# A change to a kernel

A Trainium2 kernel in raw Bass. Each change is traced through the code before it is run; then its result is given, and at the end why.

## The inputs

From the reference program:

~~~python
kernel_name = 'mk_vit_tower_postln_d2_tok_img768_r4_590d81'
~~~

The reference program's inputs, by name, type and shape:

~~~text
x: float32 [32, 96, 96, 3]
L0_tok_W_proj: float32 [768, 192]
L0_tok_b_proj: float32 [192]
L0_tok_cls_token: float32 [1, 1, 192]
L0_tok_pos_embedding: float32 [37, 192]
L0_attn_U_Q: float32 [96, 192]
L0_attn_V_Q: float32 [192, 96]
L0_attn_U_K: float32 [96, 192]
L0_attn_V_K: float32 [192, 96]
L0_attn_U_V: float32 [96, 192]
L0_attn_V_V: float32 [192, 96]
L0_attn_bias_q: float32 [192]
L0_attn_bias_k: float32 [192]
L0_attn_bias_v: float32 [192]
L0_attn_M_U: float32 [16, 64]
L0_attn_M_V: float32 [64, 16]
L0_ffn_slots: float32 [64, 192]
L0_ffn_scale: float32 [64]
L0_ffn_fc1_weight: float32 [64, 192, 768]
L0_ffn_fc1_bias: float32 [64, 768]
L0_ffn_fc2_weight: float32 [64, 768, 192]
L0_ffn_fc2_bias: float32 [64, 192]
L0_ffn_norm_weight: float32 [192]
L1_attn_Wq: float32 [192, 384]
L1_attn_Wk: float32 [192, 384]
L1_attn_Wv: float32 [192, 192]
L1_attn_lambda_p: float32 [12, 1, 1]
L1_attn_Wo: float32 [192, 192]
L1_attn_bo: float32 [192]
L1_ffn_P: float32 [8, 192, 16]
L1_ffn_C: float32 [8, 64, 16]
L1_ffn_W1: float32 [8, 64, 16, 32]
L1_ffn_b1: float32 [8, 64, 32]
L1_ffn_W2: float32 [8, 64, 32, 16]
L1_ffn_b2: float32 [8, 64, 16]
L1_ffn_G1: float32 [128, 64]
L1_ffn_g1b: float32 [64]
L1_ffn_G2: float32 [64, 192]
L1_ffn_g2b: float32 [192]
~~~

## The kernel

This version passes the check below. Parts that the changes do not touch are left out, as marked.

~~~python
from contextlib import ExitStack
import concourse.bass as bass
from concourse import mybir
B, T, D = 32, 37, 192
NPATCH = T - 1
PD = 768
PC = PD // 128
NH, HD = 12, 16
HH = NH // 2
FH = D // 2
R0 = 96
RM = 64
SLOTS = 64
# ... lines 14 to 16 left out
QP = 4
QB = 2 * QP
QUADS = PAIRS // QP
QT = QB * T
ROWS = 64 + T
GS = 4
GROUPS = SLOTS // GS
TOK = B * T
SEG, SR, SM, SH, SK, SG = 8, 16, 64, 32, 4, 64
CH = SM * SH // 128
TC = 396
TP = 3 * TC
TT = 10
TZ = TT * 128
PARTS = 3
# ... lines 32 to 35 left out
WORK = 12400
def tower(nc, io):
# ... lines 38 to 42 left out
    ds = bass.ds
    def spread(ap, axis, n):
        ap = ap.unsqueeze(axis)
        shape = list(ap.shape)
        shape[axis] = n
        return ap.to_broadcast(shape)
    def nth(step, per, n):
        return step * per + n
    def settle(eng, s, value):
        eng.wait_ge(s, value)
        eng.sem_inc(s_settled, 1)
    with ExitStack() as ctx:
# ... lines 55 to 60 left out
        TALL, SHORT = GS * HID, GS * HID // 2
        FC2 = HC * GS * D
        KH, ZW = 2 * QB * HH * T, SEG * TP // 2
        W1_WORDS = SEG * SM * SH // 2
        W1_AT = PARTS * 4 * TZ // 2 + ZW + 2 * 128 + 2 * SG + D
        early = sb("early", [128, PC * QB * T + PC * D + KH + 2 * SLOTS * B])
        stream = sb("stream", [128, W1_AT + W1_WORDS])
        def tenant(home, rows, at, shape, dt=f32):
            n = 1
            for x in shape:
                n *= x
            words = n // (2 if dt == bf16 else 1)
            ap = home[0:rows, at:at + words]
            if dt != f32:
                ap = ap.bitcast(dt)
            names = "abcde"[:len(shape)]
            kw = {c: x for c, x in zip(names, shape)}
            return ap.rearrange(f"p ({' '.join(names)}) -> p {' '.join(names)}", **kw)
        class Tenants:
            def __init__(self, home, at=0):
                self.home, self.at = home, at
            def __call__(self, shape, dt=f32):
                ap = tenant(self.home, shape[0], self.at, shape[1:], dt)
# ... lines 84 to 86 left out
                self.at += n // (2 if dt == bf16 else 1)
                assert self.at <= self.home.shape[1], (self.at, self.home.shape)
                return ap
        patches = tenant(early, 128, 0, [PC, QB, T])
# ... lines 91 to 97 stand in the diff
        fc2 = tenant(stream, 128, 2 * (TALL + SHORT), [2, HC, GS, D])
        fc1_b = tenant(stream, GS, 2 * (TALL + SHORT + FC2), [2, HID])
        k_heads1 = tenant(stream, FH, 12 * D, [2, 2, QB, HH, T])
        w1s = tenant(stream, ZR, W1_AT, [SEG, SM * SH], bf16)
# ... lines 102 to 106 left out
        gate_parts = tenant(stream, 128, 0, [PARTS, 4, TZ], bf16)
        zs = tenant(stream, ZR, PARTS * 4 * TZ // 2, [SEG, TP], bf16)
        ws = tenant(early, PARTS * 32, 0, [2 * SEG, TP], bf16)
# ... lines 110 to 117 left out
        prep = Tenants(early, PC * QB * T + PC * D + KH)
# ... lines 119 to 129 left out
        middle = sb("middle", [128, PARTS * 4 * 64 + SM // 8 * 64])
# ... lines 131 to 139 left out
        slots = prep([SLOTS, D])
        slot_scale = sb("slot_scale", [SLOTS, 1])
        slot_n = sb("slot_n", [SLOTS, 4])
        slot_dir = prep([SLOTS, D])
        slots_t = sb("slots_t", [FH, 2, SLOTS])
        slot_sel = sb("slot_sel", [GS, 128])
# ... lines 146 to 149 left out
        work = sb("work", [128, WORK])
        w = Tenants(work)
        v_blk = w([128, QB, HH, 2 * (HD + 1)])
# ... lines 153 to 166 left out
        shared = w.at
        H_STRIDE = 64
        h_t = w([FH, 2, QB, H_STRIDE])
        q_t = w([FH, 2, 2, QB * T])
        sq = attn2
        shifted = w([128, 2, NH, T])
        probs_t = w([128, 2, HH, ROWS])
        tok_t = w([FH, QP, 2, ROWS])
# ... lines 175 to 181 stand in the diff
        dw2 = r([128, QP, T])
        disp = r([128, QP, SLOTS])
        ce = r([128, QP, SLOTS])
        de = r([128, QP, T])
        cw = sb("cw", [128, QP, 2 * SLOTS])
        w = Tenants(work, shared)
        tall_ring = w([128, 2, GS * B])
        short_ring = w([128, 2, GS * B])
# ... lines 190 to 192 left out
        moe_end = w.at
        w = Tenants(work)
        w2 = w([128, CH, SEG, 32])
        unit_at = w.at
        act_out = w([128, 4, 416])
        gated = w([128, 8, 416])
        unit_end = w.at
        z = w([128, TZ])
        mlp_out = w([128, 2, 416])
        left_a = w([128, SEG * SM])
        gate_t = w([128, SEG * SM])
# ... lines 204 to 207 left out
        w = Tenants(work, unit_at)
        z_parts = w([128, PARTS, TP], bf16)
        z_left = tenant(work, 128, unit_end + TZ, [TP])
        scored_b = w([128, 2, SEG, SM + SK])
        gate_e_b = w([128, SEG * SM])
        gate_b = w([128, SEG * SM])
        left_b = w([128, SEG * SM])
# ... lines 215 to 217 left out
        gate_sum_b = w([128, 2, SEG])
        assert w.at <= unit_end
        w = Tenants(early)
        scored_c = w([128, 2, SEG, SM + SK])
        gate_e_c = w([128, SEG * SM])
        gate_c = w([128, SEG * SM])
        left_c = w([128, SEG * SM])
        top8_c = w([128, SEG, 8])
        top4_c = w([128, SEG, 8])
        top_e_c = w([128, SEG, SK])
        gate_sum_c = w([128, 2, SEG])
        scored = [tenant(rowc[:, :, :].rearrange("p a d -> p (a d)"), 128, 0, [2, SEG, SM + SK]), scored_b, scored_c]
        gate_e = [tenant(cw[:, :, :].rearrange("p j s -> p (j s)"), 128, 0, [SEG * SM]), gate_e_b, gate_e_c]
        gate = [tenant(early, 128, SEG * TP + SEG * SM, [SEG * SM]), gate_b, gate_c]
        gate_left = [left_a, left_b, left_c]
        top8, top4 = [top8_a, top8_b, top8_c], [top4_a, top4_b, top4_c]
        top_e, gate_sum = [top_e_a, top_e_b, top_e_c], [gate_sum_a, gate_sum_b, gate_sum_c]
        w = Tenants(early)
        y2 = w([128, PAIRS, D])
        x3_t = w([FH, 2, B, T])
        comb_r = w([128, QP, ROWS])
        P = ctx.enter_context(nc.psum_tensor("P", [128, 8, 512], f32))
# ... lines 240 to 251 left out
        s_consts = sem("s_consts_set")
# ... lines 253 to 265 left out
        s_xp = sem("s_xn_pairs")
# ... lines 267 to 286 left out
        def pe_turn(pe, L, it, src, ready, per, past=0):
            for j in range(QP):
                pe.wait_ge(ready, nth(it, per, past * per + j + 1))
                for kc in range(2):
                    at = ((j % 2) * 2 + kc) * 128
# ... lines 292 to 295 left out
        def take_turned(eng, copy, L, it, g, dst):
            eng.wait_ge(L["h_turned"], nth(it, 2, g + 1))
            src = P[0:FH, 4 + g, :].rearrange("p (j k e r) -> p j k e r", j=2, k=2, e=2)
            for j in range(2):
                copy(dst[:, :, 4 * g + 2 * j:4 * g + 2 * j + 2, 0:T], src[:, j, :, :, 0:T]).then_inc(L["h_t"], 1)
        def pe_qk(pe, L, it, which, w_q, w_k):
            pe.wait_ge(L["h_t"], nth(it, QP, QP))
            for m in which:
                for w, at, made in ((w_q, 4 * m, "q_made"), (w_k, 4 * m + 2, "k_made")):
                    for mc in range(2):
# ... lines 306 to 308 left out
                        mm.then_inc(L[made], 1)
# ... lines 310 to 366 left out
        def pe_attention(pe, L, it, maps, k_heads, after_first=None, before_turn=None, beside_mix=None):
# ... lines 368 to 403 left out
        def dve_v(dve, L, it, maps, bias):
            for half in range(2):
                dve.wait_ge(L["v_made"], nth(it, 2, half + 1))
                for e in range(2):
                    rows = slice(64 * e, 64 * e + T)
                    src = P[rows, v_bank(maps) + half, 0:4 * FH].rearrange("p (b h d) -> p b h d", b=4, d=HD)
                    dst = v_blk[rows, 4 * half:4 * half + 4, :, e * (HD + 1):e * (HD + 1) + HD]
# ... lines 411 to 416 left out
        def dve_softmax(dve, L, it, maps, u):
# ... lines 418 to 423 left out
            dve.tensor_tensor(shifted[0:ROWS, u % 2, :, :], src, spread(row_max[0:ROWS, u % 2, :], 2, T),
                              ALU.subtract).then_inc(L["shifted"], 1)
# ... lines 426 to 435 left out
        def act_attention(act, L, it, maps, after_first=None):
# ... lines 437 to 444 left out
        def dve_norm(dve, L, it, maps, u):
# ... lines 446 to 461 left out
            dve.tensor_tensor(out, o[:, :, 0:HD], spread(by, 2, HD), ALU.mult).then_inc(L["normed"], 1)
            if m:
                dve.wait_ge(L["normed"], nth(it, U, u + 1))
                dve.tensor_tensor(attn[0:ROWS, j, :], attn[0:ROWS, j, :], attn2[0:ROWS, j % 2, :],
                                  ALU.subtract).then_inc(L["mapped"], 1)
        def dve_attention(dve, L, it, maps, between=None):
# ... lines 468 to 475 left out
        def pe_turn_rows(pe, it, src, ready, turned, bank):
            for j in range(QP):
                pe.wait_ge(ready, nth(it, QP, j + 1))
                for kc in range(2):
                    at = ((j % 2) * 2 + kc) * ROWS
# ... lines 481 to 499 left out
        def ln_scale(dve, L, it, src, dst):
            dve.wait_ge(L["rstd"], nth(it, 1, 1))
            for j in range(QP):
                dve.tensor_scalar(dst[0:ROWS, j, :], src[0:ROWS, j, :], mv[0:ROWS, j, 0:1], rstd[0:ROWS, j:j + 1],
                                  ALU.subtract, ALU.mult).then_inc(L["h_out"], 1)
# ... lines 505 to 558 left out
        s_zc = sem("s_z_taken")
        s_zp = sem("s_z_split_steps")
# ... lines 561 to 576 left out
        s_g0 = sem("s_gate_first_part")
        s_g1 = sem("s_gate_second_part")
        s_g2 = sem("s_gate_third_part")
        s_gl = sem("s_gate_rest")
        s_ws = sem("s_gate_parts_stacked")
# ... lines 582 to 604 left out
        def moe_sync(sp):
# ... lines 606 to 609 left out
            def gather(groups, at, to):
                for u in range(2):
                    sp.wait_ge(s_yd[u], 16 + 16 * (groups // 2))
                for e in range(2):
                    sp.dma_start(y2[64 * e + at:64 * e + to, :, :],
                                 y_dram.rearrange("s (p e) d -> e s p d", e=2)[e, at:to]).then_inc(s_y2, 16)
# ... lines 616 to 624 left out
            for dst, name in ((w_q1, "w_q1"), (w_k1, "w_k1"), (w_v1, "w_v1"), (w_o1, "w_o1")):
                sp.dma_start(dst, io[name]).then_inc(s_late, 16)
# ... lines 627 to 630 left out
            for dst, name in ((z_proj, "z_proj"), (out1_w, "out1_w"), (out2_w, "out2_w"),
                              (score_w, "score_w")):
                sp.dma_start(dst, io[name]).then_inc(s_late2, 16)
            sp.wait_ge(s_split_out, 16 * 5)
            w1v = w1_dram.rearrange("n (s r) c -> n r s c", r=SR)
            for k, part in enumerate((0, 0, 0, 1, 1, 2)):
                sp.dma_start(w1s[SR * k:SR * (k + 1), :, :], w1v[part]).then_inc(s_w1s, 16)
            b1v = b1_dram.rearrange("n (o s a) c -> n o s (a c)", o=1, s=SEG)
            for part in range(PARTS):
                sp.dma_start(w1s[6 * SR + part:6 * SR + part + 1, :, :], b1v[part]).then_inc(s_w1s, 16)
        def moe_pe(pe):
            def first(it, u):
# ... lines 643 to 648 left out
                for n in range(2):
                    for j in range(GS):
                        pe.matmul(P[32 * j:32 * j + B, 2 * u + n, 0:HID // 2], tall_ring[:, u, B * j:B * (j + 1)],
                                  fc1_tall[:, u, j, n * (HID // 2):(n + 1) * (HID // 2)],
                                  start=False, stop=False, skip_group_check=True)
                pe.wait_ge(s_fc1_short[u], nth(it, 16, 16))
                for n in range(2):
                    for j in range(GS):
                        mm = pe.matmul(P[32 * j:32 * j + B, 2 * u + n, 0:HID // 2], short_ring[:, u, B * j:B * (j + 1)],
                                       fc1_short[:, u, j % 2, n * (HID // 2):(n + 1) * (HID // 2)],
                                       start=False, stop=True, skip_group_check=True)
                mm.then_inc(s_hid, 1)
            def second(it, u):
# ... lines 662 to 667 left out
                pe.matmul(P[:, 6 + u, 0:D], slot_sel[:, :], fc2_b[:, u, :],
                          start=True, stop=False, skip_group_check=True)
                pe.wait_ge(s_ht, nth(it, 2, u + 1))
                for c in range(HC):
                    for j in range(GS):
                        mm = pe.matmul(P[32 * j:32 * j + B, 6 + u, 0:D], hidden_t[:, u, c, B * j:B * (j + 1)],
                                       fc2[:, u, c, j, :], start=False, stop=(c == HC - 1), skip_group_check=True)
# ... lines 675 to 684 left out
        def moe_act(act):
            act.wait_ge(s_yt, 2 + 2 * QUADS)
            def stage(it, u):
                act.copy(tall_ring[:, u, :],
# ... lines 689 to 695 stand in the diff
                act.activation(hidden[:, u, :, :], P[:, 2 * u:2 * u + 2, 0:HID // 2], ACT.Gelu).then_inc(s_act, 1)
            stage(0, 0)
            stage(0, 1)
# ... lines 699 to 713 left out
        def split_pool(pool):
            def parts(rows, cols, out, base):
                src, left = split_in[0:rows, 0:cols], split_left[0:rows, 0:cols]
                pool.tensor_copy(out[:, 0, :], src).then_inc(s_split, 1)
                pool.wait_ge(s_split, base + 1)
                pool.tensor_tensor(left, src, out[:, 0, :], ALU.subtract).then_inc(s_split, 1)
# ... lines 720 to 722 left out
                pool.tensor_tensor(out[:, 2, :], left, out[:, 1, :], ALU.subtract).then_inc(s_split, 1)
# ... lines 724 to 740 left out
            for n in range(2):
                pool.dma_start(split_in[0:PARTS * 32, :], io["gate_sel"][:, n]).then_inc(s_split_in, 16)
                pool.wait_ge(s_split_in, 16 * (7 + n))
                pool.tensor_copy(gate_sel[:, 4 * n:4 * n + 4, :].rearrange("p c m -> p (c m)"),
                                 split_in[0:PARTS * 32, :]).then_inc(s_split, 1)
# ... lines 746 to 752 left out
        def l1_pe(pe):
            def combine(quad, j):
                pe.wait_ge(s_cr, nth(quad, 1, 1))
                pe.matmul(P[0:ROWS, 2 + j % 2, MIX:MIX + D], comb_r[:, j, :],
                          y2[:, ds(quad * QP + j, 1), :].rearrange("p a d -> p (a d)"),
                          start=True, stop=True, skip_group_check=True).then_inc(s_mix, 1)
            def turn_x3(quad):
                for j in range(QP):
                    pe.wait_ge(LO["h_out"], nth(quad, QP, j + 1))
                    for kc in range(2):
                        at = ((j % 2) * 2 + kc) * 128
# ... lines 764 to 798 left out
        def l1_dve(dve):
            def combined(quad, j):
                dve.wait_ge(s_mix, nth(quad, QP, j + 1))
                dve.tensor_tensor(xn[0:ROWS, j:j + 1, :], P[0:ROWS, 2 + j % 2, MIX:MIX + D].unsqueeze(1),
                                  h1_all[0:ROWS, ds(quad * QP + j, 1), :], ALU.add).then_inc(L0["resid"], 1)
# ... lines 804 to 843 left out
        def take_x3(eng, copy, quad, g):
            eng.wait_ge(LO["h_turned"], nth(quad, 2, g + 1))
            src = P[0:FH, 4 + g, :].rearrange("p (j k e r) -> p j k e r", j=2, k=2, e=2)
            for j in range(2):
                copy(x3_t[:, :, ds(quad * QB + (4 * g + 2 * j), 2), :], src[:, j, :, :, 0:T]).then_inc(LO["h_t"], 1)
# ... lines 849 to 862 left out
        def l1_pool(pool):
            def stage(quad):
                pool.tensor_copy(comb_r[:, :, :], combine_all[:, ds(quad * QP, QP), :]).then_inc(s_cr, 1)
            def step(it, first, last):
# ... lines 867 to 872 left out
                pool.tensor_tensor(h3_all[0:ROWS, ds(it * QP, QP), :], h_out[0:ROWS, :, :],
                                   spread(rowc[0:ROWS, 5, :], 1, QP), ALU.add).then_inc(s_h3, 1)
# ... lines 875 to 882 left out
        def prep_pe(pe):
# ... lines 884 to 899 left out
            for kc in range(2):
                pe.transpose(P[0:FH, 5, kc * SLOTS:(kc + 1) * SLOTS], slot_dir[:, kc * FH:(kc + 1) * FH],
                             ident[0:SLOTS, 0:SLOTS])
# ... lines 903 to 905 left out
        def prep_dve(dve):
            dve.memset(P[:, :, :], 0.0).then_inc(s_psum0, 1)
            dve.memset(negh[:, :], -0.5).then_inc(s_consts, 1)
# ... lines 909 to 915 stand in the diff
            dve.wait_ge(s_small, SMALL)
            dve.tensor_reduce(pair_rows[:, :], ident[:, :].rearrange("p (q a) -> p a q", a=2), AX,
                              ALU.add).then_inc(s_prep_misc, 1)
            dve.tensor_tensor(embed_add[:, :], rowc[:, 0, :], rowc[:, 1, :], ALU.add).then_inc(s_prep_misc, 1)
            dve.tensor_tensor(bias_km[:, :, :], spread(bias_qk[:, 1, :], 2, HH), spread(hmask[:, :], 1, 2),
# ... lines 921 to 937 left out
            dve.tensor_copy(embed_add_t[:, :, :], P[0:FH, 5, 128:128 + 2 * T].rearrange("p (k t) -> p k t", k=2)).then_inc(s_prep_misc, 1)
            dve.memset(h_t[:, :, :, :], 0.0).then_inc(s_prep_misc, 1)
            dve.tensor_copy(slots_t[:, :, :], P[0:FH, 5, 0:2 * SLOTS].rearrange("p (k s) -> p k s", k=2)).then_inc(s_prep_misc, 1)
# ... lines 941 to 947 stand in the diff
        def embed(pe, q):
            pe.wait_ge(s_patches, 16 * (q + 1))
            for mc in range(2):
                embed_half(pe, q, mc)
        def embed_half(pe, q, mc):
            for c in range(PC):
                mm = pe.matmul(P[0:FH, embed_bank(q, mc), 0:QT], w_patch[:, c, mc * FH:(mc + 1) * FH],
                               patches[:, c, :, :], start=(c == 0), stop=(c == PC - 1))
            mm.then_inc(s_emb, 1)
        def embed_bank(q, mc):
# ... lines 958 to 964 stand in the diff
                    pe.wait_ge(L0["normed"], QP * q)
                pe_qk(pe, L0, q, (0,), w_q0, w_k0)
                if q >= 1:
# ... lines 968 to 978 left out
            def tok_rows(q):
                for j in range(QP):
                    pe.wait_ge(s_tok, QP * q + j + 1)
                    for kc in range(2):
                        at = ((j % 2) * 2 + kc) * ROWS
                        mm = pe.transpose(P[0:FH, 3 + 3 * (j // 2), at:at + ROWS], tok[0:ROWS, j, kc * FH:(kc + 1) * FH],
# ... lines 985 to 987 left out
            def logits(q):
                for j in range(QP):
                    pe.wait_ge(s_tokt, 2 * q + j // 2 + 1)
                    for kc in range(2):
# ... lines 992 to 1003 stand in the diff
                for j in range(QP):
                    for e in range(2):
                        r = slice(64 * e, 64 * e + SLOTS)
                        mm = pe.matmul(P[64 * e:64 * e + T, 3, j * SLOTS:(j + 1) * SLOTS], dw[r, j, :], ident[r, r],
                                       start=True, stop=True, skip_group_check=True)
# ... lines 1009 to 1012 left out
            def slot_inputs(q):
                pe.wait_ge(s_dt, q + 1)
                pe.wait_ge(s_xp, q + 1)
# ... lines 1016 to 1018 left out
                for e in range(2):
                    rows = slice(64 * e, 64 * e + T)
                    for j in range(QP):
# ... lines 1022 to 1032 stand in the diff
                    pe.wait_ge(s_patches, 16 * (q + 1))
                    pe.wait_ge(L0["v_ready"], 4 * q)
                    if q >= 2:
                        pe.wait_ge(s_tokt, 2 * (q - 1))
# ... lines 1037 to 1079 left out
            return row.rearrange("t (r k) -> t k r", k=2)
        def by_half(row):
            return row.rearrange("t (k r) -> t k r", k=2)
# ... lines 1083 to 1089 stand in the diff
        def h_first(q):
            return h1_all[:, q * QP:(q + 1) * QP, :]
        def l0_dve(dve):
            dve.wait_ge(s_prep_misc, PREP_MISC)
            def embedded(q, mc):
# ... lines 1095 to 1098 left out
                dve.tensor_tensor(h_t[:, mc, :, 0:T], P[0:FH, embed_bank(q, mc), 0:QT].rearrange("p (b t) -> p b t", t=T),
                                  spread(embed_add_t[:, mc, :], 1, QB), ALU.add).then_inc(L0["h_t"], 2)
# ... lines 1101 to 1103 left out
            def shares(q):
                lg = P[0:ROWS, 7, 0:QP * SLOTS].rearrange("p (j s) -> p j s", j=QP)
                lt = P[:, 7, QP * SLOTS:QP * SLOTS + QP * T].rearrange("p (j t) -> p j t", j=QP)
                dve.wait_ge(s_lg, q + 1)
                dve.wait_ge(s_lt, q + 1)
                dve.tensor_reduce(rmx[0:ROWS, 0, :], lg, AX, ALU.max).then_inc(s_cd, 1)
                dve.tensor_reduce(rmx[:, 3, :], lt, AX, ALU.max).then_inc(s_cd, 1)
                dve.wait_ge(s_cd, 11 * q + 1)
                dve.tensor_tensor(cw2[0:ROWS, :, :], lg, spread(rmx[0:ROWS, 0, :], 2, SLOTS), ALU.subtract).then_inc(s_cd, 1)
                dve.wait_ge(s_cd, 11 * q + 2)
                dve.tensor_tensor(dw2[:, :, :], lt, spread(rmx[:, 3, :], 2, T), ALU.subtract).then_inc(s_cd, 1)
            def weights(q):
# ... lines 1116 to 1132 left out
                dve.tensor_tensor(dw[:, :, :], de[:, :, :], spread(rmx[:, 5, :], 2, T), ALU.mult).then_inc(s_cd, 1)
            def dispatch(q):
# ... lines 1135 to 1137 left out
                dve.tensor_copy(disp[0:ROWS, :, :], P[0:ROWS, 3, 0:QP * SLOTS].rearrange("p (j s) -> p j s", j=QP)).then_inc(s_dt, 1)
            def mixed(q, j):
# ... lines 1140 to 1152 left out
                dve.scalar_tensor_tensor(crossed(x[0:ROWS, j, :]), by_half(attn[0:ROWS, j, :]), mv[0:ROWS, j, 0:1],
                                         by_half(rowc[0:ROWS, 2, :]), ALU.subtract, ALU.mult).then_inc(s_xw, 1)
# ... lines 1155 to 1174 left out
            for q in range(QUADS):
# ... lines 1176 to 1179 left out
                if q:
                    shares(q - 1)
# ... lines 1182 to 1197 left out
            shares(QUADS - 1)
            weights(QUADS - 1)
            dispatch(QUADS - 1)
            dve.wait_ge(s_y, 2 * QUADS - 1)
# ... lines 1202 to 1208 stand in the diff
                    act.wait_ge(L0["h_turned"], 2 * q + g + 1)
                    act.copy(h_first(q)[0:ROWS, 2 * g:2 * g + 2, :].rearrange("p j d -> p (j d)"),
                             P[0:ROWS, 4 + g, 0:2 * D]).then_inc(s_hin, 1)
            def rows(q):
                for g in range(2):
                    act.wait_ge(s_tokp, 2 * q + g + 1)
                    act.copy(tok_t[:, 2 * g:2 * g + 2, :, :].rearrange("p j k t -> p (j k t)"),
# ... lines 1216 to 1221 left out
            def combine_rows(q):
                act.wait_ge(s_cp, q + 1)
                act.copy(combine_all[:, q * QP:(q + 1) * QP, :],
                         P[:, 7, 0:QP * ROWS].rearrange("p (j t) -> p j t", j=QP)).then_inc(s_ct, 1)
            def slot_rows(q):
                if q + 1 < QUADS:
                    act.wait_ge(s_y, 2 * q + 1)
                    take_y(act.copy, q, 0)
                act.wait_ge(s_y, 2 * q + 2)
                take_y(act.copy, q, 1)
            front(0)
            for q in range(QUADS):
                act_exp(act, L0, q, 1, 0)
                if q:
                    rows(q - 1)
# ... lines 1237 to 1250 left out
            rows(QUADS - 1)
# ... lines 1252 to 1254 left out
        def l0_pool(pool):
            for q in range(QUADS):
# ... lines 1257 to 1262 left out
                pool.tensor_tensor(norms[0:ROWS, 2:4, :], norms[0:ROWS, 0:2, :], spread(negh[0:ROWS, :], 1, 2),
# ... lines 1264 to 1273 left out
                for j in range(QP):
                    pool.tensor_scalar(h1_all[0:ROWS, q * QP + j, :], attn[0:ROWS, j, :], mv[0:ROWS, j, 0:1],
                                       norms[0:ROWS, 2, j:j + 1], ALU.subtract, ALU.mult).then_inc(L0["h_out"], 1)
# ... lines 1277 to 1284 stand in the diff
            sp.sem_inc(s_yt, 2)
            sp.sem_inc(LO["h_t"], QP)
            for u in range(2):
                sp.sem_inc(s_yd[u], 16)
            for dst, name in SMALL_LOADS:
                sp.dma_start(dst[:], io[name]).then_inc(s_small, 16)
            moe_sync_first(sp)
            for q in range(1, QUADS):
# ... lines 1293 to 1299 stand in the diff
        AHEAD = 2
        STACKED = 16 * 4 * PARTS
        FIRST = 3
        WIDE = [384, 384, 416]
        FROM = [0, 384, 768]
        def part_of(c):
            return slice(FROM[c], FROM[c] + WIDE[c])
        PRODUCTS = [(0, 0), (0, 1), (1, 0), (0, 2), (1, 1), (2, 0)]
        BEGINS = {3: 0, 4: 24, 5: 74, 6: 98, 7: NU + 18, 8: NU + 42, 9: NU + 74}
        def beside(n, at):
            for t, begin in BEGINS.items():
                if n == begin + at:
                    return t
        def kit(t):
            return t if t < FIRST else 0
        def score_bank(t):
            return 3 + t if t < FIRST else gate_bank(t)
        def gate_bank(t):
            return (6, 7, 3)[t] if t < FIRST else 7 if t in (3, 4, 7, 8) else 6
        def mlp_sync(sp):
# ... lines 1320 to 1322 left out
            sp.wait_ge(s_zp, SPLIT)
            sp.dma_start(z_dram.rearrange("n p t -> p n t"), z_parts[:, :, :]).then_inc(s_zd, 16)
            sp.wait_ge(s_zd, 16)
            zv = z_dram.rearrange("n (s r) t -> n r s t", r=SR)
            for k, part in enumerate((0, 1, 2, 0, 1, 0)):
                sp.dma_start(zs[SR * k:SR * (k + 1), :, :], zv[part]).then_inc(s_zs, 16)
            for n in range(3):
# ... lines 1330 to 1342 stand in the diff
            pe.wait_ge(LO["h_t"], QP + QP * QUADS)
            pe.wait_ge(s_late2, 16 * 4)
            for n, (at, cols) in enumerate(CHUNKS):
                for kc in range(2):
                    mm = pe.matmul(P[:, n, 0:cols], z_proj[:, kc, :],
                                   x3_t[:, kc, :, :].rearrange("p b t -> p (b t)")[:, at:at + cols],
                                   start=(kc == 0), stop=(kc == 1))
                mm.then_inc(s_z, 1)
            def scores(t):
                if t < FIRST:
                    pe.wait_ge(s_zc, min(3, -(-(t + 1) * 128 // TC)))
                elif t in (4, 6, 8):
                    pe.wait_ge(s_gq, t - FIRST)
# ... lines 1356 to 1369 left out
            def hidden_rows(n):
# ... lines 1371 to 1374 left out
                pe.matmul(P[:, n % 3, 0:WIDE[c]], w1s[:, seg, (hh * (CH // 2) + i) * 128:(hh * (CH // 2) + i + 1) * 128],
                          zs[:, seg, part_of(c)], start=True, stop=True).then_inc(s_u1, 1)
            def gate_rows(n):
                c, sq, hh, i, j = UNITS[n]
                if n % NU == 0:
                    pe.wait_ge(s_ws, (c + 1) * STACKED)
# ... lines 1381 to 1395 left out
            def expert_out(n):
# ... lines 1397 to 1399 left out
                pe.matmul(P[32 * j:32 * j + 32, 6 + sq, 0:WIDE[c]], w2[:, hh * (CH // 2) + i, seg, :], gated[:, n % 8, 0:WIDE[c]],
                          start=False, stop=(hh == 1 and i == CH // 2 - 1), skip_group_check=True).then_inc(s_u2, 1)
# ... lines 1402 to 1437 left out
        def mlp_act(act):
            act.wait_ge(LO["h_out"], QP * QUADS)
            for n, (at, cols) in enumerate(CHUNKS):
                act.wait_ge(s_z, n + 1)
                act.copy(z[:, at:at + cols], P[:, n, 0:cols]).then_inc(s_zc, 1)
            act.wait_ge(s_h3, QUADS)
            act.wait_ge(s_zb, 1)
            def take_scores(t):
                act.wait_ge(s_sc, t + 1)
                if t >= FIRST:
                    act.wait_ge(s_rp, t)
                    act.wait_ge(s_sh, t)
                act.copy(scored[kit(t)][:, 0, :, 0:SM],
                         P[:, score_bank(t), :].rearrange("p (s m) -> p s m", m=SM)).then_inc(s_sr, 1)
# ... lines 1452 to 1457 left out
            def first_part(t):
                act.wait_ge(s_gt, t + 1)
                act.copy(gate_parts[:, 0, :, columns(t)],
                         P[:, gate_bank(t), :].rearrange("p (s t) -> p s t", s=4)).then_inc(s_g0, 1)
            def second_part(t):
                act.wait_ge(s_gl, t + 1)
                act.copy(gate_parts[:, 1, :, columns(t)],
                         gate_left[kit(t)][:, :].rearrange("p (s t) -> p s t", s=4)).then_inc(s_g1, 1)
            def take_gates(t):
                act.wait_ge(s_gt, t + 1)
                act.wait_ge(s_g2, t)
                act.copy(gate_t[:, :], P[:, gate_bank(t), :]).then_inc(s_gq, 1)
            def take_sum(c, sq):
                act.wait_ge(s_u2, c * NU + (sq + 1) * (NU // 2))
                act.copy(mlp_out[:, sq, 0:WIDE[c]], P[:, 6 + sq, 0:WIDE[c]]).then_inc(s_ac, 1)
            def out_rows(c):
                act.wait_ge(s_o1, c + 1)
                act.activation(out_t[:, part_of(c)], P[0:SG, 7, 0:WIDE[c]], ACT.Gelu_apprx_tanh,
# ... lines 1476 to 1486 stand in the diff
                first_part(t)
                second_part(t)
            act.wait_ge(s_g2, FIRST)
# ... lines 1490 to 1512 left out
        def mlp_dve(dve):
            dve.wait_ge(LO["h_out"], QP * QUADS)
            dve.memset(z[:, TOK:TZ], 0.0).then_inc(s_zb, 1)
            dve.wait_ge(LO["h_t"], QP + QP * QUADS)
            dve.wait_ge(s_h3, QUADS)
            for u in range(FIRST):
                dve.memset(scored[u][:, 0, :, SM:SM + SK], LOW).then_inc(s_zb, 1)
# ... lines 1520 to 1531 left out
            def four(t):
# ... lines 1533 to 1535 left out
                dve.tensor_tensor(top_e[u][:, :, :], top8[u][:, :, 0:SK], top8[u][:, :, 0:1].to_broadcast([128, SEG, SK]),
                                  ALU.subtract).then_inc(s_t4, 1)
# ... lines 1538 to 1545 left out
            def shares(t):
                u = kit(t)
                dve.wait_ge(s_ge, 2 * t + 1)
                dve.tensor_reduce(gate_sum[u][:, 0, :], top_e[u][:, :, :], AX, ALU.add).then_inc(s_gs, 1)
                dve.wait_ge(s_gs, 2 * t + 1)
                dve.reciprocal(gate_sum[u][:, 1, :], gate_sum[u][:, 0, :]).then_inc(s_gs, 1)
            def select(t):
                u = kit(t)
                dve.wait_ge(s_gn, t + 1)
                dve.wait_ge(s_rp, t + 1)
                if t >= FIRST:
                    dve.wait_ge(s_gt, t)
                dve.scalar_tensor_tensor(gate[u][:, :].rearrange("p (s m) -> p s m", m=SM), scored[u][:, 1, :, 0:SM], LOW,
                                         gate_e[u][:, :].rearrange("p (s m) -> p s m", m=SM),
                                         ALU.is_equal, ALU.mult).then_inc(s_gate, 1)
            def rest(t):
                dve.wait_ge(s_g0, t + 1)
                dve.tensor_tensor(gate_left[kit(t)][:, :].rearrange("p (s t) -> p s t", s=4),
                                  P[:, gate_bank(t), :].rearrange("p (s t) -> p s t", s=4),
                                  gate_parts[:, 0, :, columns(t)], ALU.subtract).then_inc(s_gl, 1)
            def top(t):
# ... lines 1567 to 1582 stand in the diff
                dve.wait_ge(s_ua, n + 1)
                dve.wait_ge(s_bc, n + 1)
                if n >= 8:
                    dve.wait_ge(s_u2, n - 7)
# ... lines 1587 to 1601 left out
                if t:
                    shares(t)
                t = beside(n, 19)
                if t:
                    select(t)
        def mlp_pool(pool):
            def shifted_scores(t):
                u = kit(t)
                pool.wait_ge(s_mx, t + 1)
                if t >= FIRST:
                    pool.wait_ge(s_gate, t)
                pool.tensor_tensor(gate_e[u][:, :].rearrange("p (s m) -> p s m", m=SM), scored[u][:, 0, :, 0:SM],
                                   top8[u][:, :, 0:1].to_broadcast([128, SEG, SM]), ALU.subtract).then_inc(s_sh, 1)
            def scaled(t):
# ... lines 1616 to 1618 left out
                pool.tensor_tensor(gate_e[u][:, :].rearrange("p (s m) -> p s m", m=SM),
                                   gate_e[u][:, :].rearrange("p (s m) -> p s m", m=SM),
                                   spread(gate_sum[u][:, 1, :], 2, SM), ALU.mult).then_inc(s_gn, 1)
            def third_part(t):
                pool.wait_ge(s_g1, t + 1)
                if t >= FIRST:
                    pool.wait_ge(s_gl, t + 1)
                pool.tensor_tensor(gate_parts[:, 2, :, columns(t)], gate_left[kit(t)][:, :].rearrange("p (s t) -> p s t", s=4),
                                   gate_parts[:, 1, :, columns(t)], ALU.subtract).then_inc(s_g2, 1)
            def parts(t):
                g = gate_t[:, :].rearrange("p (s t) -> p s t", s=4)
                pool.wait_ge(s_gq, t + 1 - FIRST)
                pool.tensor_copy(gate_parts[:, 0, :, columns(t)], g).then_inc(s_g0, 1)
                pool.wait_ge(s_g0, t + 1)
                left = gate_left[kit(t)][:, :].rearrange("p (s t) -> p s t", s=4)
                pool.tensor_tensor(left, g, gate_parts[:, 0, :, columns(t)], ALU.subtract).then_inc(s_gl, 1)
                pool.wait_ge(s_gl, t + 1)
                pool.tensor_copy(gate_parts[:, 1, :, columns(t)], left).then_inc(s_g1, 1)
# ... lines 1637 to 1648 left out
        def last_pe(pe):
            for q in range(QUADS):
# ... lines 1651 to 1654 left out
                for j in range(QP):
                    for e in range(2):
                        b = q * QB + 2 * j + e
                        mm = pe.matmul(P[64 * e:64 * e + T, 2 + 2 * (q % 2) + j // 2, (j % 2) * D:(j % 2 + 1) * D],
                                       out_t[:, b * T:(b + 1) * T], out2_w[:, :], start=True, stop=True,
                                       skip_group_check=True)
# ... lines 1661 to 1824 left out
~~~

## The check

Each version is built for the chip and then run in the instruction-level simulator with its race detector on. The run must end, and the outputs must be finite and agree with the reference within bounds. A version can fail by a data race, a semaphore race, a deadlock, NaN or inf, wrong values, a read of memory that it has not written, or a refusal by the build. The simulator fills memory that was never written with NaN and refuses most reads of bytes that still belong to an earlier tile.

## Change 1, to the kernel above

~~~diff
--- before.py
+++ after.py
@@ -91,7 +91,7 @@
         w_patch = tenant(early, 128, PC * QB * T, [PC, D])
         k_heads0 = tenant(early, FH, PC * QB * T + PC * D, [1, 2, QB, HH, T])
         y_tall = tenant(early, 128, PC * QB * T + PC * D + KH, [SLOTS, B])
-        y_short = tenant(early, 128, PC * QB * T + PC * D + KH + SLOTS * B, [SLOTS // 2, B])
+        y_short = tenant(early, 128, PC * QB * T + PC * D + KH + SLOTS * B, [SLOTS, B])
         fc1_tall = tenant(stream, 128, 0, [2, GS, HID])
         fc1_short = tenant(stream, 128, 2 * TALL, [2, GS // 2, HID])
         pair_rows = sb("pair_rows", [128, 2])
@@ -175,7 +175,7 @@
         xn = w([128, QP, D])
         tok = h_out
         xn_q = [xn, h_in]
-        xn_pair = tenant(work, 128, shared + 2 * QB * H_STRIDE + 2 * QT, [QP, 130])
+        xn_pair = tenant(work, 128, shared + 2 * QB * H_STRIDE + 2 * QT, [QP, 128])
         r = Tenants(stream, 2 * (TALL + SHORT + FC2 + HID))
         cw2 = r([128, QP, SLOTS])
         dw = r([128, QP, T])
@@ -689,7 +689,7 @@
                          y_tall[:, ds(it * 2 * GS + u * GS, GS), :].rearrange("p s b -> p (s b)")).then_inc(s_yr, 1)
                 for a in range(2):
                     act.activation(short_ring[:, u, a * 2 * B:(a + 1) * 2 * B],
-                                   y_short[:, ds(it * GS + u * (GS // 2), GS // 2), :].rearrange("p s b -> p (s b)"),
+                                   y_short[:, ds(it * 2 * GS + u * GS + a * (GS // 2), GS // 2), :].rearrange("p s b -> p (s b)"),
                                    ACT.Copy, scale=pair_rows[:, a:a + 1]).then_inc(s_yr, 1)
             def active(it, u):
                 act.wait_ge(s_hid, nth(it, 2, u + 1))
@@ -909,7 +909,6 @@
             dve.memset(v_blk[:, :, :, :], 0.0).then_inc(s_vz, 1)
             dve.memset(cw[:, :, :], 0.0).then_inc(s_consts, 1)
             dve.memset(probs[:, :, :, :, :], 0.0).then_inc(s_consts, 1)
-            dve.memset(xn_pair[:, :, :], 0.0).then_inc(s_consts, 1)
             dve.wait_ge(s_vz, 1)
             dve.memset(v_blk[0:T, :, :, HD:HD + 1], 1.0).then_inc(s_consts, 1)
             dve.memset(v_blk[64:64 + T, :, :, 2 * HD + 1:2 * HD + 2], 1.0).then_inc(s_consts, 1)
@@ -941,7 +940,7 @@
         PREP_MISC = 10
         def prep_pool(pool):
             pool.wait_ge(s_slot, 1)
-            pool.wait_ge(s_consts, 6)
+            pool.wait_ge(s_consts, 5)
             pool.tensor_scalar(slot_n[:, 1:2], slot_n[:, 0:1], TINY, None, ALU.max).then_inc(s_prep_pool, 1)
             pool.wait_ge(s_prep_pool, 1)
             pool.tensor_tensor(slot_n[:, 2:3], slot_n[:, 1:2], negh[0:SLOTS, 0:1], ALU.pow).then_inc(s_prep_pool, 1)
@@ -958,7 +957,7 @@
             return 2 + mc if q == 0 else 6
         def l0_pe(pe):
             pe.wait_ge(s_prep_misc, PREP_MISC)
-            pe.wait_ge(s_consts, 6)
+            pe.wait_ge(s_consts, 5)
             def front(q):
                 if q >= 1:
                     pe.wait_ge(L0["shifted"], QP * q)
@@ -992,12 +991,11 @@
                         mm = pe.matmul(P[0:ROWS, 7, j * SLOTS:(j + 1) * SLOTS], tok_t[:, j, kc, :], slots_t[:, kc, :],
                                        start=(kc == 0), stop=(kc == 1), skip_group_check=True)
                 mm.then_inc(s_lg, 1)
-                for j in range(QP):
-                    for e in range(2):
-                        for kc in range(2):
-                            mm = pe.matmul(P[64 * e:64 * e + SLOTS, 7, QP * SLOTS + j * T:QP * SLOTS + (j + 1) * T], slots_t[:, kc, :],
-                                           tok_t[:, j, kc, 64 * e:64 * e + T],
-                                           start=(kc == 0), stop=(kc == 1), skip_group_check=True)
+                for e in range(2):
+                    for kc in range(2):
+                        mm = pe.matmul(P[64 * e:64 * e + SLOTS, 7, QP * SLOTS:QP * SLOTS + QP * T], slots_t[:, kc, :],
+                                       tok_t[:, :, kc, 64 * e:64 * e + T],
+                                       start=(kc == 0), stop=(kc == 1), skip_group_check=True)
                 mm.then_inc(s_lt, 1)
             def turn_weights(q):
                 pe.wait_ge(s_cd, 11 * q + 11)
@@ -1022,11 +1020,9 @@
                         pe.matmul(P[:, y_bank(e), j * SLOTS:(j + 1) * SLOTS], xn_q[q % 2][rows, j, 0:128],
                                   disp[rows, j, :], start=True, stop=True, skip_group_check=True)
                     for j in range(QP):
-                        at = QP * SLOTS + j * (SLOTS // 2)
-                        for a in range(2):
-                            mm = pe.matmul(P[:, y_bank(e), at:at + SLOTS // 2], xn_pair[rows, j, 1 - a:129 - a],
-                                           disp[rows, j, :].rearrange("t (g a s) -> t a g s", a=2, s=2)[:, a],
-                                           start=(a == 0), stop=(a == 1), skip_group_check=True)
+                        at = (QP + j) * SLOTS
+                        mm = pe.matmul(P[:, y_bank(e), at:at + SLOTS], xn_pair[rows, j, :], disp[rows, j, :],
+                                       start=True, stop=True, skip_group_check=True)
                     mm.then_inc(s_y, 1)
             def next_half(q, mc):
                 if mc == 0:
@@ -1083,7 +1079,7 @@
         def y_bank(e):
             return 7 - e
         def take_y(copy, q, e):
-            for y, at, n in ((y_tall, 0, SLOTS), (y_short, QP * SLOTS, SLOTS // 2)):
+            for y, at, n in ((y_tall, 0, SLOTS), (y_short, QP * SLOTS, SLOTS)):
                 dst = y[:, :, q * QB:(q + 1) * QB].rearrange("p s (j e) -> p e j s", e=2)[:, e]
                 ins = copy(dst, P[:, y_bank(e), at:at + QP * n].rearrange("p (j s) -> p j s", j=QP))
             ins.then_inc(s_yt, 1)
@@ -1202,7 +1198,7 @@
             take_y(dve.tensor_copy, QUADS - 1, 0)
         def l0_act(act):
             act.wait_ge(s_prep_misc, PREP_MISC)
-            act.wait_ge(s_consts, 6)
+            act.wait_ge(s_consts, 5)
             def front(q):
                 act_q(act, L0, q, 1, (0,), bias_qm, k_heads0)
                 for g in range(2):
@@ -1277,8 +1273,8 @@
                 settle(pool, s_xn, QP * q + QP)
                 if q:
                     settle(pool, s_y, 2 * q)
-                pool.tensor_copy(xn_pair[0:ROWS, :, 1:129].rearrange("p j (r a) -> p j r a", a=2)[:, :, :, 0],
-                                 xn_q[q % 2][0:ROWS, :, 128:D]).then_inc(s_xp, 1)
+                pool.tensor_copy(xn_pair[0:ROWS, :, :].rearrange("p j (r a) -> p j r a", a=2),
+                                 spread(xn_q[q % 2][0:ROWS, :, 128:D], 3, 2)).then_inc(s_xp, 1)
         def l0_sync(sp):
             sp.dma_start(w_patch[:, :, :], io["w_patch"]).then_inc(s_wpatch, 16)
             sp.dma_start(patches[:, :, :, :], io["patches"][0]).then_inc(s_patches, 16)
@@ -1293,7 +1289,7 @@
                 sp.wait_ge(s_emb, 2 * q)
                 sp.dma_start(patches[:, :, :, :], io["patches"][q]).then_inc(s_patches, 16)
         CHUNKS = [(n * TC, min(TC, TOK - n * TC)) for n in range(3)]
-        SPLIT = 4
+        SPLIT = 12
         UNITS = [(c, sq, hh, i, j) for c in range(3) for sq in range(2) for hh in range(2) for i in range(CH // 2)
                  for j in range(4)]
         NU = len(UNITS) // 3
@@ -1330,13 +1326,14 @@
                 if n:
                     sp.wait_ge(s_ws, n * STACKED)
                 tiles = -(-(FROM[n] + WIDE[n]) // 128)
-                sp.wait_ge(s_g1, tiles)
-                sp.wait_ge(s_g2, tiles)
-                for part in range(PARTS):
-                    for q in range(4):
-                        dst = ws[32 * part:32 * (part + 1), :, part_of(n)]
-                        sp.dma_start(dst.rearrange("p (s q) t -> p q s t", q=4)[:, q],
-                                     gate_parts[32 * q:32 * (q + 1), part, :, part_of(n)]).then_inc(s_ws, 16)
+                for part, made in enumerate((s_g0, s_g1, s_g2)):
+                    sp.wait_ge(made, tiles)
+                    stage_gates(sp, n, part)
+        def stage_gates(eng, n, part):
+            for q in range(4):
+                dst = ws[32 * part:32 * (part + 1), :, part_of(n)]
+                eng.dma_start(dst.rearrange("p (s q) t -> p q s t", q=4)[:, q],
+                              gate_parts[32 * q:32 * (q + 1), part, :, part_of(n)]).then_inc(s_ws, 16)
         def columns(t):
             return slice(t * 128, (t + 1) * 128)
         def mlp_pe(pe):
@@ -1476,11 +1473,7 @@
                                bias=out1_b[:, 0:1]).then_inc(s_ot, 1)
             for t in range(FIRST):
                 take_scores(t)
-            act.wait_ge(s_zc, 3)
-            act.copy(z_parts[:, 0, :], z[:, 0:TP]).then_inc(s_zp, 1)
             exps(0)
-            act.wait_ge(s_zp, 2)
-            act.copy(z_parts[:, 1, :], z_left[:, :]).then_inc(s_zp, 1)
             exps(1)
             exps(2)
             for t in range(FIRST):
@@ -1567,16 +1560,27 @@
                 largest(t, 0, SEG)
                 four(t)
                 mark(t, 0, SEG)
+            def split_z(n):
+                here = slice(n * TC, (n + 1) * TC)
+                dve.wait_ge(s_zc, n + 1)
+                dve.tensor_copy(z_parts[:, 0, here], z[:, here]).then_inc(s_zp, 1)
+                dve.wait_ge(s_zp, 4 * n + 1)
+                dve.tensor_tensor(z_left[:, here], z[:, here], z_parts[:, 0, here], ALU.subtract).then_inc(s_zp, 1)
+                dve.wait_ge(s_zp, 4 * n + 2)
+                dve.tensor_copy(z_parts[:, 1, here], z_left[:, here]).then_inc(s_zp, 1)
+                dve.wait_ge(s_zp, 4 * n + 3)
+                dve.tensor_tensor(z_parts[:, 2, here], z_left[:, here], z_parts[:, 1, here], ALU.subtract).then_inc(s_zp, 1)
+            for n in range(3):
+                split_z(n)
             top(0)
-            dve.wait_ge(s_zp, 1)
-            dve.tensor_tensor(z_left[:, :], z[:, 0:TP], z_parts[:, 0, :], ALU.subtract).then_inc(s_zp, 1)
             top(1)
+            shares(0)
             top(2)
-            dve.wait_ge(s_zp, 3)
-            dve.tensor_tensor(z_parts[:, 2, :], z_left[:, :], z_parts[:, 1, :], ALU.subtract).then_inc(s_zp, 1)
-            for t in range(FIRST):
-                shares(t)
-                select(t)
+            shares(1)
+            select(0)
+            shares(2)
+            select(1)
+            select(2)
             for t in range(FIRST):
                 rest(t)
             for n in range(3 * NU):
~~~

### Trace

1. Hunks in diff order.
 - `y_short`: [32,32] to [64,32], at the end of `early`.
 - `xn_pair`: [QP,130] to [QP,128], in `work`.
 - MoE `stage`: a new slice of `y_short` per `a`.
 - The `xn_pair` memset goes; `s_consts` waits go from 6 to 5 in three places.
 - `logits`: the `lt` matmuls merge over `j`, bank 7, `s_lt`.
 - `slot_inputs`: one short matmul per `j` at `(QP + j) * SLOTS`, banks 6 and 7, `s_y`.
 - `take_y`: the short half is SLOTS wide.
 - Pool copy fills `xn_pair` with each feature twice, `s_xp`.
 - `SPLIT` 4 to 12; the z split moves from ScalarE and VectorE to VectorE alone, three chunks, `s_zp`.
 - `mlp_sync`: each part of `ws` is sent after its own semaphore (`s_g0`, `s_g1`, `s_g2`) instead of after both `s_g1` and `s_g2`.
 - ScalarE loses its two z copies and the waits `s_zc` 3 and `s_zp` 2.
 - VectorE reorders `shares` and `select` among the `top` calls.

2. Space of `early`: 1776 + 1152 + 3552 + 4096 = 10576 words. `y_short` starts at 8528 and takes 2048, ending at 10576, so it fits. Its top 1024 words lie above the start of `prep` (word 6480); some `prep` tenants are left out, so nothing is claimed about them.

3. Meaning of the short path. `xn_pair[2r+a]` is now feature 128+r for both `a`, so `y_short[2r+a, slot]` holds every slot. `stage` takes slots `it*8 + u*4 + 2a`, two of them, scaled by `pair_rows[:, a]`, which is 1 where p%2 equals `a`. Output columns `a*2*B` onward are slots 2a and 2a+1. PE uses `fc1_short[:, u, j % 2]` with j = 2a+s, the same assignment as before. At it=7, u=1, a=1 the slice is 62..63, in range.

4. Is `xn_pair` read where unwritten? The Pool copy writes rows 0..100, all 128 columns (64 x 2). The matmuls read rows 0..36 and 64..100. All of it is written, and `s_xp` orders it; `settle(pool, s_y, 2 * q)` guards rewriting. The 512 words fit in the 592 of the second half of `q_t`. No NaN here.

5. `s_consts`: the increments left are `negh`, `cw`, `probs` and two `v_blk` ones, five. The three changed waits ask for 5.

6. Bank 7 and 6 use: short columns run from 256 to 512, exactly the bank's 2 KiB. Each group is one matmul with start and stop, so clearing the bits harms no open group. `lt`: moving operand [96, 4, 37] is 148 columns to 256..403, in order (j, t), which `shares` reads as "(j t)". The two `e` groups lie in quadrants 0-1 and 2-3, and each finishes its `kc` pair before the next. The preceding loop waited `s_tokt` up to 2q+2, so all four `j` are present.

7. z split. Chunk n runs `s_zp` 4n+1 .. 4n+4, only VectorE increments it, total 12 = `SPLIT`. Chunk 2 reads z up to 1188, past TOK = 1184, where `dve.memset(z[:, TOK:TZ], 0.0)` wrote. Is that read ordered? `s_zc` 3 does not cover it, since ScalarE increments `s_zc` before it waits `s_zb`. However, VectorE waits such as `s_zp` 1 and 7 lie between, met by increments of later VectorE instructions; the Trainium skill's PSUM page calls that queue strict FIFO, and increments fire at completion. The memset has finished by then.
 Deadlock is not seen: `s_zc` needs only PE and ScalarE work that precedes any `top`.

8. Reordered `shares`/`select`: `shares(0)` waits `s_ge` 1, from `exps(0)`, which needs the results of `top(0)`. `s_gs` waits are 1, 3, 5 in unchanged order, and `s_gate` still counts 0, 1, 2. `exps` lines are left out, but before the change all ran ahead of any `select`. No cycle appears.

9. `ws` staging. Before, the sync queue waited `s_g1` and `s_g2` at 3 (n=0, tiles = ceil(384/128) = 3) before any write to `ws`. Now for part 0 it waits only `s_g0` at 3, then writes `ws[0:32, :, 0:384]`. Does anything still use those bytes?
 - `ws = tenant(early, PARTS * 32, 0, [2 * SEG, TP], bf16)`: row s starts at word 594·s; columns 0..383 take 192 words. Row 4 covers words 2376..2567.
 - The third kit is in `w = Tenants(early)`: `scored_c` 0..1087, `gate_e_c` 1088..1599, `gate_c` 1600..2111, `left_c` 2112..2623.
 Row 4 of `ws` therefore lies wholly inside `left_c`, on partitions 0..31.

10. Who uses `left_c`, and when? `rest(2)` on VectorE does `dve.wait_ge(s_g0, t + 1)`, that is 3, and then writes `gate_left[2]`, which is `left_c`. After `s_gl` 3, `second_part(2)` on ScalarE reads it; after `s_g1` 3, `third_part(2)` on Pool reads it too.
 The DMA and `rest(2)` are thus released by the same increment, `first_part(2)`'s `s_g0` of 3. Does another wait on the sync queue hold the DMA? The waits printed ahead of it in `mlp_sync` are `s_zp` 12 and `s_zd` 16, both about z; the `if n:` wait is skipped at n=0. None concerns `s_gl`, `s_g1` or `s_g2`. Nothing on VectorE waits for `s_ws` before `rest(2)`.

11. So the part 0 DMA writes bytes that VectorE writes and ScalarE and Pool read with no ordering. The removed pair of waits was the only printed order: `s_g2` at 3 meant that `third_part(2)` had finished reading `left_c`. Part 1, sent at `s_g1` 3, likewise meets `third_part(2)`'s read of `left_c`, on partitions 32..63.

12. Sources of the transfers themselves are sound: part 0 of `gate_parts` is complete at `s_g0` 3, so only the destination is at fault. Later trips (n=1, 2) use `gate_left[0]` in `work`, clear of `ws`.

13. Weighing: the short-slot path, the merged logits and the z split hold on the printed lines. The early part 0 transfer onto `left_c` is unordered on every schedule, and the race detector should report it before wrong values are compared. The forecast is a data race in the gate staging.

Verdict before the run: it fails with a data race (chance of passing: 5 in 100).

### Result

The version failed with a data race.

~~~text
RaceCondition: Single-core race (core 0)
WRITE(early) without proper synchronization with prior op WRITE(early) that updates s_gate_parts_stacked to 16, but this WRITE only waited on s_gate_parts_stacked >= 0. The prior op is SDMA packets on HWDGE queue of SP (qSPDynamicHW) engines 0,1,2,3,4,5,6,7,8,9,10,11,12,13,14,15 (#148 on engine 0).
Prior Instruction I-262 :  SP DMACopy wait:S[s_gate_first_part]>=3 out=[dt.bfloat16@early_set:[[21152, 32], [4752, 4], [1, 384]]] in=[dt.bfloat16@stream_set:[[42400, 32], [1280, 4], [1, 384]]] queue=qSPDynamicHW mode=Copy oob_is_err=True cce_op=AluOpType.bypass single_packet=False ant_dge_precooked=False  update:S[s_gate_parts_stacked]+=16
Current Instruction I-6683 : DVE TensorTensor wait:S[s_gate_first_part]>=3 out=[dt.float32@early_set+2112:[[10576, 128], [1, 512]]] in=[dt.float32@P_set+1536:[[4096, 128], [1, 512]], dt.bfloat16@stream_set+256:[[42400, 128], [1280, 4], [1, 128]]] op=AluOpType.subtract  update:S[s_gate_rest]++1
~~~

## Trying a fix

Steps 9 to 11 found this fault. I-262 is part 0's first DMA into `ws` (32 partitions, row step 4752, 384 columns), released by `s_gate_first_part` 3. I-6683 is `rest(2)` writing `left_c` at `early+2112`. Trip 0 must first wait for the last reader, `third_part(2)`.

~~~diff
--- before.py
+++ after.py
@@ -1326,4 +1326,6 @@
                 if n:
                     sp.wait_ge(s_ws, n * STACKED)
+                else:
+                    sp.wait_ge(s_g2, FIRST)
                 tiles = -(-(FROM[n] + WIDE[n]) // 128)
                 for part, made in enumerate((s_g0, s_g1, s_g2)):
~~~

`s_g2` at 3 follows `third_part(2)`, which waited for `second_part(2)` through `s_g1` 3, and that one waited for `rest(2)`. All uses of `left_c` therefore end before trip 0 writes. Trips 1 and 2 keep per-part release. No count or space changes, and nothing up to `s_g2` 3 needs `s_ws`. The left-out Pool lines and values not yet compared remain the risk, a modest one. Chance of passing: 88 in 100.

The patched version passed the check.

The run confirms the cure: the race is gone; the patched version was not run on a chip. The patch gives up the early start of parts 0 and 1 in trip 0, where the per-part waits now hold nothing back; trips 1 and 2 keep theirs. "must first wait" holds only while `left_c` lies under `ws`; moving its tenant would also do.

## Why change 1 failed

The rule behind the message is that two accesses to the same bytes, one by a DMA of the sync queue and one by a compute engine, at least one of them a write, need an order one way or the other, by a wait or by a chain of waits. In the passing kernel `sp.wait_ge(s_g1, tiles)` and `sp.wait_ge(s_g2, tiles)` put `rest(2)` and its readers first. A chip can be harmed too: by the Trainium skill's page "DMA: Bandwidth & Descriptors", any semaphore wait for a DMA happens on the issuing sequencer before dispatch, and no such wait held this DMA behind `rest(2)` and its readers, so residues and gate parts can overwrite each other (not run).

The trace in hindsight. Steps 9, 10 and 11 decided it, and they hold.

Step 7 is false in "`s_zc` needs only PE and ScalarE work": before its first matmul `mlp_pe` also waits `s_late2` at 64, raised by DMAs on the sync queue. Step 8 is unsupported in "before the change all ran ahead of any `select`": the old `select(0)` came after the three `top` calls and `shares(0)`, which waits `s_ge` 1, and itself waits `s_gn` 1 and `s_rp` 1; no printed line put `exps(2)` before it. Step 8 also rests on the left-out body of `exps`.

The patched version keeps the short-slot path, the merged logits, the z split and the `shares`/`select` order, so the simulator accepts them together. Step 11's second overlap, part 1 against `third_part(2)`, is closed by the same wait.

To carry over. When a transfer is released by an earlier semaphore than before, check its destination as well as its source: list every tenant that overlays the destination bytes and find the wait, or the chain of waits, that puts its last use before the transfer.
